# Index staging in the edge-gather loop of a two-layer GCN kernel: when SP may refill the stage buffers

A Trainium2 kernel in raw Bass, reviewed for correctness before it was run.

## The reference

~~~python
import numpy as np
import jax
import jax.numpy as jnp
def _softmax(x, axis=-1):
    return jax.nn.softmax(x, axis=axis)
def _gelu(x):
    return jax.nn.gelu(x, approximate=True)
def _silu(x):
    return jax.nn.silu(x)
def _sigmoid(x):
    return jax.nn.sigmoid(x)
def _layernorm(x, axis=-1, eps=1e-05):
    m = jnp.mean(x, axis=axis, keepdims=True)
    v = jnp.var(x, axis=axis, keepdims=True)
    return (x - m) / jnp.sqrt(v + eps)
def _scatter_add(tgt, idx, src, axis=0):
    return tgt.at[idx].add(src)
def _segment_sum(src, seg, n):
    return jax.ops.segment_sum(src, seg, n)
kernel_name = 'mk_gnn_resnorm_d1_gnn_r8_cd370e'
def setup_inputs(seed: int=0):
    np.random.seed(seed)
    _w = jnp.asarray
    def _rec_inputs():
        import jax
        import jax.numpy as jnp
        _gk = jax.random.key(seed)
        x = -0.0001394 + 0.9999 * jax.random.normal(jax.random.fold_in(_gk, 1), (6250, 768), jnp.float32)
        _s = jax.random.randint(jax.random.fold_in(_gk, 2), (50000,), 0, 6250, jnp.int32)
        _d = jax.random.randint(jax.random.fold_in(_gk, 3), (50000,), 0, 6250, jnp.int32)
        _loop = jnp.arange(6250, dtype=jnp.int32)
        src = jnp.concatenate([_s, _d, _loop])
        dst = jnp.concatenate([_d, _s, _loop])
        _o = jnp.argsort(dst, stable=True)
        src = src[_o]
        dst = dst[_o]
        edge_weight = jax.random.uniform(jax.random.fold_in(_gk, 12), (106250,), jnp.float32, 0.0, 0.999998)
        return (x, src, dst, edge_weight)
    x, src, dst, edge_weight = _rec_inputs()
    def _L0_gnn_setup():
        import jax, jax.numpy as jnp
        import numpy as np
        N = 6250
        E = 62500
        D = 768
        H = 256
        R = 32
        def _gcn(x, W, b, row, col, ew):
            x = x @ W
            n = x.shape[0]
            deg = jax.ops.segment_sum(ew, col, num_segments=n) + 1.0
            dinv = jax.lax.rsqrt(deg)
            norm = dinv[row] * ew * dinv[col]
            agg = jax.ops.segment_sum(norm[:, None] * x[row], col, num_segments=n)
            return agg + (dinv * dinv)[:, None] * x + b
        key = jax.random.key(seed)
        ks = jax.random.split(key, 8)
        d = D // R
        w = lambda k, sh: jax.random.normal(k, sh, jnp.float32) * 0.05
        return {'x': jax.random.normal(ks[0], (N, D), jnp.float32), 'edge_index': jax.random.randint(ks[1], (2, E), 0, N), 'edge_weight': jax.random.uniform(ks[2], (E,), jnp.float32), 'Wd': w(ks[3], (D, d)), 'bd': jnp.zeros((d,), jnp.float32), 'Wu': w(ks[4], (d, D)), 'bu': jnp.zeros((D,), jnp.float32), 'W1': w(ks[5], (D, H)), 'b1': jnp.zeros((H,), jnp.float32), 'W2': w(ks[6], (H, D)), 'b2': jnp.zeros((D,), jnp.float32)}
    _L0_gnn_all = _L0_gnn_setup()
    _L0_gnn_in = {k: v for k, v in _L0_gnn_all.items() if k in ('Wd', 'bd', 'Wu', 'bu', 'W1', 'b1', 'W2', 'b2')}
    del _L0_gnn_all
    return {'x': x, 'src': src, 'dst': dst, 'edge_weight': edge_weight, 'L0_gnn_Wd': _L0_gnn_in['Wd'], 'L0_gnn_bd': _L0_gnn_in['bd'], 'L0_gnn_Wu': _L0_gnn_in['Wu'], 'L0_gnn_bu': _L0_gnn_in['bu'], 'L0_gnn_W1': _L0_gnn_in['W1'], 'L0_gnn_b1': _L0_gnn_in['b1'], 'L0_gnn_W2': _L0_gnn_in['W2'], 'L0_gnn_b2': _L0_gnn_in['b2']}
def reference(x, src, dst, edge_weight, L0_gnn_Wd, L0_gnn_bd, L0_gnn_Wu, L0_gnn_bu, L0_gnn_W1, L0_gnn_b1, L0_gnn_W2, L0_gnn_b2):
    import jax
    import jax.numpy as jnp
    def _L0_gnn_ref(x, edge_index, edge_weight, Wd, bd, Wu, bu, W1, b1, W2, b2):
        import jax, jax.numpy as jnp
        import numpy as np
        N = 6250
        E = 62500
        D = 768
        H = 256
        R = 32
        def _gcn(x, W, b, row, col, ew):
            x = x @ W
            n = x.shape[0]
            deg = jax.ops.segment_sum(ew, col, num_segments=n) + 1.0
            dinv = jax.lax.rsqrt(deg)
            norm = dinv[row] * ew * dinv[col]
            agg = jax.ops.segment_sum(norm[:, None] * x[row], col, num_segments=n)
            return agg + (dinv * dinv)[:, None] * x + b
        h = jax.nn.relu(x @ Wd + bd) @ Wu + bu + x
        row, col = (edge_index[0], edge_index[1])
        h = jax.nn.relu(_gcn(h, W1, b1, row, col, edge_weight))
        h = _gcn(h, W2, b2, row, col, edge_weight)
        return h
    edge_index = jnp.stack([src, dst])
    x = _layernorm(x + _L0_gnn_ref(x, edge_index, edge_weight, L0_gnn_Wd, L0_gnn_bd, L0_gnn_Wu, L0_gnn_bu, L0_gnn_W1, L0_gnn_b1, L0_gnn_W2, L0_gnn_b2), axis=-1)
    return x
_drawn_inputs = setup_inputs
def setup_inputs(seed=0):
    import zlib
    import numpy as np
    out = dict(_drawn_inputs(seed))
    spreads = {'L0_gnn_bd': (0.0, 0.8),
     'L0_gnn_bu': (0.0, 0.1),
     'L0_gnn_b1': (0.0, 0.1),
     'L0_gnn_b2': (0.0, 0.1)}
    factors = {'L0_gnn_Wd': 3.261}
    for name, (base, spread) in spreads.items():
        noise = np.random.default_rng([zlib.crc32(name.encode()), seed]).standard_normal(out[name].shape)
        drawn = base * np.exp(spread * noise) if base else spread * noise
        out[name] = jnp.asarray(drawn.astype(out[name].dtype))
    for name, factor in factors.items():
        out[name] = (out[name] * factor).astype(out[name].dtype)
    return out
~~~

## The kernel before

This version failed with a data race:

~~~text
RaceCondition: Single-core race (core 0)
WRITE(idx_stage0) without proper synchronization with prior op READ(idx_stage0) that updates landed0 to 16, but this WRITE only waited on landed0 >= 0. The current op is SDMA packets on HWDGE queue of SP (qSPDynamicHW) engines 0,1,2,3,4,5,6,7,8,9,10,11,12,13,14,15 (#72 on engine 0).
Prior Instruction I-275 :  PL DMACopy out=[dt.float32@gathered_set:[[4096, 128], [1, 256]]] in=[dt.float32@tab0_set:[[256, 6272], [1, 256]], dt.int32@idx_stage0_set:[[8, 128], [1, 1]], R[Pool_last_index_273]] queue=qPoolDynamic mode=Copy oob_is_err=True cce_op=AluOpType.bypass single_packet=False ant_dge_precooked=False  update:S[landed0]+=16
Current Instruction I-149 :  SP DMACopy out=[dt.int32@idx_stage0_set:[[8, 128], [1, 8]], R64[SP_bcreg0_lo:SP_bcreg0_hi]] in=[dt.int32@src_half_set:R[SP_tmp_147][[8, 128], [1, 8]], R64[SP_bcreg0_lo:SP_bcreg0_hi]] queue=qSPDynamicHW mode=Copy oob_is_err=True cce_op=AluOpType.bypass single_packet=False ant_dge_precooked=True  update:S[idx_in0]+=16
~~~

~~~python
from contextlib import ExitStack
import concourse.bass as bass
from concourse import mybir
F32 = mybir.dt.float32
I32 = mybir.dt.int32
ALU = mybir.AluOpType
ACT = mybir.ActivationFunctionType
AX = mybir.AxisListType
P = 128
N, D, H, R = 6250, 768, 256, 24
E = 106250
TILES = -(-N // P)
DK = D // P
HK = H // P
GC = 4
BG = 4
BC = GC * BG
CHUNKS = -(-E // (P * BC)) * BC
GROUPS = CHUNKS // GC
BLOCKS = CHUNKS // BC
HALF = BC // 2
ZW = H + R
XR = 4
DEG = CHUNKS // TILES + 1
LOOP_TILES = TILES // XR * XR
DEG_LAST = CHUNKS - LOOP_TILES * DEG
REC, R_XC, R_TD, R_T0 = 12, 0, 5, 8
EPS = 1e-5
LAYERS = 2
def gcn_kernel(nc, xT, x_rows, src_half, dst_cols, ew_cols, dst_blocks, w1d, wuT, bd, w2, b1, b2,
               tab, plan_d, first_d, out):
    ctx = ExitStack()
    with ctx:
        def sb(name, shape, dt=F32):
            return ctx.enter_context(nc.sbuf_tensor(name, shape, dt))
        def ps(name, shape):
            return ctx.enter_context(nc.psum_tensor(name, shape, F32))
        def sem(name):
            return ctx.enter_context(nc.semaphore(name))
        acc = sb("acc", [P, TILES, H])
        gathered = sb("gathered", [P, BC, H])
        sel = sb("sel", [P, 2, GC, P])
        sel_x = sb("sel_x", [P, GC, P])
        local_x = sb("local_x", [P, GC])
        idx_stage = [sb(f"idx_stage{h}", [P, HALF], I32) for h in range(2)]
        iota_i = sb("iota_i", [P, P], I32)
        iota = sb("iota", [P, P])
        ident = sb("ident", [P, P])
        dst_i = sb("dst_i", [P, CHUNKS], I32)
        hi_i = sb("hi_i", [P, CHUNKS], I32)
        dst_f = sb("dst_f", [P, CHUNKS])
        hi = sb("hi", [P, CHUNKS])
        lo = sb("lo", [P, CHUNKS])
        local = sb("local", [P, CHUNKS + GC])
        ew = sb("ew", [P, CHUNKS + GC])
        first_b = sb("first_b", [P, GROUPS])
        dblk_i = sb("dblk_i", [BLOCKS, BC * P], I32)
        dblk = sb("dblk", [BLOCKS, BC * P])
        reach = sb("reach", [BLOCKS, 2, BG])
        reach_i = sb("reach_i", [BLOCKS, 2, BG], I32)
        reach_t = sb("reach_t", [BLOCKS, 2, BG])
        row_t = sb("row_t", [1, BLOCKS, 2, BG])
        extra = sb("extra", [1, GROUPS])
        zeros_r = sb("zeros_r", [1, GROUPS])
        xc = sb("xc", [1, GROUPS + 1])
        suffix = sb("suffix", [1, 2, 2 * 64])
        plan_f = sb("plan_f", [1, BLOCKS, REC])
        plan = sb("plan", [1, BLOCKS, REC], I32)
        xt = sb("xt", [P, XR, DK, P])
        w1d_s = sb("w1d_s", [P, DK, ZW])
        wuT_s = sb("wuT_s", [P, DK, R + 1])
        wu1 = sb("wu1", [R + 1, H])
        bd_s = sb("bd_s", [R, 1])
        w2_s = sb("w2_s", [P, HK, D])
        b1_s = sb("b1_s", [P, H])
        b2_s = sb("b2_s", [P, D])
        down = sb("down", [P, R])
        act_t = sb("act_t", [R + 1, P])
        one_lo = sb("one_lo", [P, 2, DEG, P])
        one_hi = sb("one_hi", [P, 2, DEG, TILES])
        deg1 = sb("deg1", [P, TILES])
        root = sb("root", [P, TILES])
        newt = sb("newt", [P, TILES])
        dinv = sb("dinv", [P, TILES])
        vbuf = sb("vbuf", [P, H])
        abuf = sb("abuf", [P, H])
        aT = sb("aT", [P, HK, P])
        xbuf = sb("xbuf", [P, D])
        rbuf = sb("rbuf", [P, D])
        obuf = sb("obuf", [P, D])
        stats = sb("stats", [P, 2, 6])
        mv = sb("mv", [P, 2])
        var = sb("var", [P, 1])
        std = sb("std", [P, 1])
        rstd = sb("rstd", [P, 1])
        fix = sb("fix", [P, 1])
        shift = sb("shift", [P, 1])
        pm = [ps(f"pm{i}", [P, 512]) for i in range(2)]
        px = ps("px", [P, 512])
        pT = ps("pT", [P, 512])
        pdeg = ps("pdeg", [P, 512])
        po = ps("po", [P, 2, 512])
        edges_in, blocks_in, w_in, small_in, w2_in = map(sem, ("edges_in", "blocks_in", "w_in", "small_in", "w2_in"))
        xt_in = [sem(f"xt_in{i}") for i in range(XR)]
        iota_ready, ones_ready, ident_ready = map(sem, ("iota_ready", "ones_ready", "ident_ready"))
        z_ready, down_ready, down_T, act_ready, h_ready, z_out = map(
            sem, ("z_ready", "down_ready", "down_T", "act_ready", "h_ready", "z_out"))
        wu1_mm, wu1_ready = sem("wu1_mm"), sem("wu1_ready")
        hot, hot_hi, deg_step = sem("hot"), sem("hot_hi"), sem("deg_step")
        reach_ready, reach_out, row_in, first_in, plan_ready = map(
            sem, ("reach_ready", "reach_out", "row_in", "first_in", "plan_ready"))
        deg_ready, root_ready, dinv_ready = sem("deg_ready"), sem("root_ready"), sem("dinv_ready")
        y1_dve, y1_act, tab1_out = sem("y1_dve"), sem("y1_act"), sem("tab1_out")
        dve = sem("dve")
        pool_own = sem("pool_own")
        idx_in = [sem(f"idx_in{h}") for h in range(2)]
        idx_used = [sem(f"idx_used{h}") for h in range(2)]
        landed = [sem(f"landed{q}") for q in range(BC)]
        chunk_used, sel_ready, group_added = sem("chunk_used"), sem("sel_ready"), sem("group_added")
        selx_ready = [sem(f"selx_ready{l}") for l in range(LAYERS)]
        extra_mm = [sem(f"extra_mm{l}") for l in range(LAYERS)]
        v_ready, y2_ready, tab2_out = sem("v_ready"), sem("y2_ready"), sem("tab2_out")
        a_ready, a_T, aT_ready, out_mm, x_in, r_ready = map(
            sem, ("a_ready", "a_T", "aT_ready", "out_mm", "x_in", "r_ready"))
        var_ready, std_ready, ln_ready, o_ready, stored = map(
            sem, ("var_ready", "std_ready", "ln_ready", "o_ready", "stored"))
        block = ctx.enter_context(nc.Block())
        def record(eng, b, lo_, n, top):
            return [eng.value_load(plan[0:1, bass.ds(b, 1), lo_ + i], min_val=0, max_val=top) for i in range(n)]
        def tiles_done(eng, b):
            return record(eng, b, R_TD, 2, TILES)
        @block.sync
        def _(sp):
            sp.dma_start(dst_i[:, :], dst_cols).then_inc(edges_in, 16)
            sp.dma_start(ew[:, :], ew_cols).then_inc(edges_in, 16)
            sp.dma_start(w1d_s[:, :, :], w1d).then_inc(w_in, 16)
            sp.dma_start(wuT_s[:, :, :], wuT).then_inc(w_in, 16)
            sp.dma_start(bd_s[:, :], bd).then_inc(w_in, 16)
            for i in range(XR):
                sp.dma_start(xt[:, i, :, :], xT[i]).then_inc(xt_in[i], 16)
            sp.dma_start(dblk_i[:, :], dst_blocks).then_inc(blocks_in, 16)
            sp.dma_start(b1_s[:, :], b1).then_inc(small_in, 16)
            sp.dma_start(b2_s[:, :], b2).then_inc(small_in, 16)
            sp.dma_start(w2_s[:, :, :], w2).then_inc(w2_in, 16)
            for h in range(2):
                sp.dma_start(idx_stage[h][:, :], src_half[h]).then_inc(idx_in[h], 16)
            sp.wait_ge(reach_ready, 1)
            sp.dma_start(plan_d, reach_t[:, :, :]).then_inc(reach_out, 16)
            sp.dma_start(first_d, reach_t[:, 0, :]).then_inc(reach_out, 16)
            sp.wait_ge(reach_out, 32)
            sp.dma_start(row_t[:, :, :, :], plan_d.rearrange("(o b) r g -> o b r g", o=1)).then_inc(row_in, 16)
            sp.dma_start(first_b[:, :], first_d.rearrange("b g -> (b g)").partition_broadcast(P)).then_inc(first_in, 16)
            with sp.Fori(0, LOOP_TILES // XR - 1) as it:
                for i in range(XR):
                    sp.wait_ge(z_ready, it * XR + (i + 1))
                    sp.dma_start(xt[:, i, :, :], xT[bass.ds(it * XR + (XR + i), 1)].rearrange("o p k n -> p (o k) n")).then_inc(xt_in[i], 16)
            for t in range(LOOP_TILES, TILES):
                sp.wait_ge(z_ready, t - XR + 1)
                sp.dma_start(xt[:, t % XR, :, :], xT[t]).then_inc(xt_in[t % XR], 16)
            for n, (who, t0, t1) in enumerate(Y1_PARTS):
                sp.wait_ge(y1_dve if who == "dve" else y1_act, 1 + sum(w == who for w, _, _ in Y1_PARTS[:n]))
                sp.dma_start(tab[0][t0 * P:t1 * P, :].rearrange("(t p) h -> p t h", p=P), acc[:, t0:t1, :]).then_inc(tab1_out, 16)
            sp.dma_start(xbuf[:, :], x_rows[0:P, :]).then_inc(x_in, 16)
            for layer in range(LAYERS):
                if layer:
                    for h in range(2):
                        sp.wait_ge(idx_used[h], layer * BLOCKS)
                        sp.dma_start(idx_stage[h][:, :], src_half[h]).then_inc(idx_in[h], 16)
                with sp.Fori(1, BLOCKS) as b:
                    for h in range(2):
                        sp.wait_ge(idx_used[h], b + layer * BLOCKS)
                        sp.dma_start(idx_stage[h][:, :], src_half[bass.ds(b * 2 + h, 1)].rearrange("o p c -> (o p) c")).then_inc(idx_in[h], 16)
        @block.gpsimd
        def _(pool):
            pool.iota(iota_i[:, :], pattern=[[1, P]], base=0, channel_multiplier=0).then_inc(pool_own, 1)
            pool.memset(ident[:, :], 0.0).then_inc(pool_own, 1)
            pool.wait_ge(pool_own, 2)
            pool.affine_select(out=ident[:, :], in_=ident[:, :], compare_op=ALU.not_equal, fill=1.0,
                               base=0, pattern=[[-1, P]], channel_multiplier=1).then_inc(ident_ready, 1)
            pool.tensor_copy(iota[:, :], iota_i[:, :]).then_inc(iota_ready, 1)
            pool.wait_ge(iota_ready, 1)
            pool.wait_ge(edges_in, 32)
            def weigh(n, c0, par, chunks):
                w = one_hi[:, par, 0:chunks, :]
                pool.wait_ge(hot, n + 1)
                pool.nop(nofuse=True)
                pool.tensor_tensor(w, w, ew[:, bass.ds(c0, chunks)].unsqueeze(2).broadcast_to([P, chunks, TILES]),
                                   ALU.mult).then_inc(hot_hi, 1)
            with pool.Fori(0, LOOP_TILES // XR) as it:
                for i in range(XR):
                    weigh(it * XR + i, (it * XR + i) * DEG, i % 2, DEG)
            weigh(LOOP_TILES, LOOP_TILES * DEG, LOOP_TILES % 2, DEG_LAST)
            for layer in range(LAYERS):
                if layer == 0:
                    pool.wait_ge(tab1_out, 16 * len(Y1_PARTS))
                else:
                    pool.wait_ge(tab2_out, 16 * TILES)
                with pool.Fori(0, BLOCKS) as b:
                    for q in range(BC):
                        if q % GC == 0:
                            pool.wait_ge(idx_in[q // HALF], (b + (1 + layer * BLOCKS)) * 16)
                            pool.wait_ge(chunk_used, b * BC + (q + GC + layer * CHUNKS))
                            pool.nop(nofuse=True)
                        pool.indirect_dma_start(
                            out=gathered[:, q, :], out_offset=None, in_=tab[layer],
                            in_offset=bass.IndirectOffsetOnAxis(idx_stage[q // HALF][:, q % HALF:q % HALF + 1], 0),
                            engine_sem=idx_used[q // HALF] if q % HALF == HALF - 1 else None,
                        ).then_inc(landed[q], 16)
        @block.tensor
        def _(pe):
            mm = nc.tensor.matmul
            pe.sem_inc(chunk_used, BC)
            pe.wait_ge(w_in, 48)
            for k in range(DK):
                last = mm(pT[0:R + 1, 0:H], wuT_s[:, k, :], w1d_s[:, k, 0:H], start=k == 0, stop=k == DK - 1)
            last.then_inc(wu1_mm, 1)
            pe.wait_ge(ones_ready, 1)
            mm(pdeg[:, 0:TILES], sel_x[:, 0, :], sel_x[:, 1, 0:TILES], start=True, stop=True)
            def degrees(par, c0, c1):
                for c in range(c0, c1):
                    last = mm(pdeg[:, 0:TILES], one_lo[:, par, c, :], one_hi[:, par, c, :], start=False, stop=True,
                              skip_group_check=True)
                return last
            def tile_product(t, i, chunks, round_):
                z = pm[i % 2]
                pe.wait_ge(xt_in[i], round_ * 16)
                pe.wait_ge(z_out, t + 1)
                for k in range(DK):
                    last = mm(z[:, 0:ZW], xt[:, i, k, :], w1d_s[:, k, :], start=k == 0, stop=k == DK - 1)
                last.then_inc(z_ready, 1)
                pe.wait_ge(hot_hi, t + 1)
                degrees(i % 2, 0, chunks // 2)
                pe.wait_ge(down_ready, t + 1)
                nc.tensor.transpose(px[0:R, 0:P], down[:, :], ident[:, :]).then_inc(down_T, 1)
                degrees(i % 2, chunks // 2, chunks).then_inc(deg_step, 1)
                pe.wait_ge(act_ready, t + 1)
                mm(z[:, 0:H], act_t[:, :], wu1[:, :], start=False, stop=True, skip_group_check=True).then_inc(h_ready, 1)
            pe.wait_ge(wu1_ready, 1)
            pe.wait_ge(ident_ready, 1)
            with pe.Fori(0, LOOP_TILES // XR) as it:
                for i in range(XR):
                    tile_product(it * XR + i, i, DEG, it + 1)
            tile_product(LOOP_TILES, 0, DEG_LAST, LOOP_TILES // XR + 1)
            pe.wait_ge(plan_ready, 1)
            pe.wait_ge(w2_in, 16)
            for layer in range(LAYERS):
                with pe.Fori(0, BLOCKS) as b:
                    x = record(pe, b, R_XC, BG + 1, GROUPS * TILES)
                    t_from, t_to = tiles_done(pe, b)
                    for k in range(BG):
                        with pe.If(x[k] < x[k + 1]):
                            with pe.Fori(x[k], x[k + 1]) as w:
                                for j in range(GC):
                                    pe.wait_ge(landed[k * GC + j], (b + (1 + layer * BLOCKS)) * 16)
                                pe.wait_ge(selx_ready[layer], w + 1)
                                for j in range(GC):
                                    last = mm(px[:, 0:H], sel_x[:, j, :], gathered[:, k * GC + j, :], start=j == 0, stop=j == GC - 1)
                                last.then_inc(extra_mm[layer], 1)
                        g = b * BG + (k + layer * GROUPS)
                        pe.wait_ge(group_added, g + 1)
                        pe.wait_ge(sel_ready, g + 1)
                        for j in range(GC):
                            q = k * GC + j
                            pe.wait_ge(landed[q], (b + (1 + layer * BLOCKS)) * 16)
                            mm(pm[k % 2][:, 0:H], sel[:, k % 2, j, :], gathered[:, q, :], start=j == 0, stop=j == GC - 1).then_inc(chunk_used, 1)
                    if layer == 1:
                        with pe.If(t_from < t_to):
                            with pe.Fori(t_from, t_to) as t:
                                pe.wait_ge(a_ready, t + 1)
                                nc.tensor.transpose(pT[:, 0:P], abuf[:, 0:P], ident[:, :])
                                nc.tensor.transpose(pT[:, P:2 * P], abuf[:, P:2 * P], ident[:, :]).then_inc(a_T, 1)
                                pe.wait_ge(aT_ready, t + 1)
                                for n in range(2):
                                    for k in range(HK):
                                        last = mm(po[:, n, 0:D // 2], aT[:, k, :], w2_s[:, k, n * (D // 2):(n + 1) * (D // 2)],
                                                  start=k == 0, stop=k == HK - 1)
                                last.then_inc(out_mm, 1)
        @block.scalar
        def _(act):
            A = nc.scalar.activation
            act.sem_inc(z_out, 2)
            act.sem_inc(y2_ready, 1)
            act.sem_inc(o_ready, 1)
            act.wait_ge(wu1_mm, 1)
            A(wu1[:, :], pT[0:R + 1, 0:H], ACT.Copy).then_inc(wu1_ready, 1)
            act.wait_ge(ones_ready, 2)
            def tile_out(t, par):
                z = pm[par]
                act.wait_ge(z_ready, t + 1)
                A(down[:, :], z[:, H:ZW], ACT.Copy).then_inc(down_ready, 1)
                act.wait_ge(down_T, t + 1)
                A(act_t[0:R, :], px[0:R, 0:P], ACT.Relu, bias=bd_s[:, :]).then_inc(act_ready, 1)
                act.wait_ge(h_ready, t + 1)
                act.nop(nofuse=True)
                A(acc[:, bass.ds(t, 1), :].rearrange("p o h -> p (o h)"), z[:, 0:H], ACT.Copy).then_inc(z_out, 1)
            with act.Fori(0, LOOP_TILES // XR) as it:
                for i in range(XR):
                    tile_out(it * XR + i, i % 2)
            tile_out(LOOP_TILES, 0)
            act.wait_ge(deg_ready, 1)
            A(root[:, :], deg1[:, :], ACT.Sqrt).then_inc(root_ready, 1)
            act.wait_ge(dinv_ready, 1)
            for who, t0, t1 in Y1_PARTS:
                if who == "act":
                    for t in range(t0, t1):
                        last = A(acc[:, t, :], acc[:, t, :], ACT.Copy, scale=dinv[:, t:t + 1])
                    last.then_inc(y1_act, 1)
            act.wait_ge(plan_ready, 1)
            with act.Fori(0, BLOCKS) as b:
                t_from, t_to = tiles_done(act, b)
                with act.If(t_from < t_to):
                    with act.Fori(t_from, t_to) as t:
                        y = acc[:, bass.ds(t, 1), :].rearrange("p o h -> p (o h)")
                        act.wait_ge(v_ready, t + 1)
                        act.nop(nofuse=True)
                        A(y, vbuf[:, :], ACT.Relu, scale=dinv[:, bass.ds(t, 1)]).then_inc(y2_ready, 1)
                        act.wait_ge(y2_ready, t + 2)
                        act.dma_start(tab[1][bass.ds(t * P, P), :], y).then_inc(tab2_out, 16)
            with act.Fori(0, BLOCKS) as b:
                t_from, t_to = tiles_done(act, b)
                with act.If(t_from < t_to):
                    with act.Fori(t_from, t_to) as t:
                        act.wait_ge(a_T, t + 1)
                        A(aT[:, :, :].rearrange("p k n -> p (k n)"), pT[:, 0:H], ACT.Copy).then_inc(aT_ready, 1)
                        act.wait_ge(r_ready, t + 1)
                        act.dma_start(xbuf[:, :], x_rows[bass.ds((t + 1) * P, P), :]).then_inc(x_in, 16)
                        act.wait_ge(var_ready, t + 1)
                        A(std[:, :], var[:, :], ACT.Sqrt).then_inc(std_ready, 1)
                        act.wait_ge(ln_ready, t + 1)
                        A(obuf[:, :], rbuf[:, :], ACT.Identity, bias=shift[:, :], scale=rstd[:, :]).then_inc(o_ready, 1)
                        act.wait_ge(o_ready, t + 2)
                        act.dma_start(out[bass.ds(t * P, P), :], obuf[:, :]).then_inc(stored, 16)
                        act.wait_ge(stored, (t + 1) * 16)
            act.wait_ge(stored, 16 * TILES)
            act.wait_ge(x_in, 16 * (TILES + 1))
        @block.vector
        def _(v):
            V = nc.vector
            own = [0]
            def link(ins):
                own[0] += 1
                ins.then_inc(dve, 1)
                v.wait_ge(dve, own[0])
            V.memset(sel_x[:, :, :], 0.0).then_inc(ones_ready, 1)
            V.memset(act_t[:, :], 1.0).then_inc(ones_ready, 1)
            v.sem_inc(group_added, 2)
            v.wait_ge(edges_in, 32)
            link(V.tensor_single_scalar(hi_i[:, :], dst_i[:, :], 7, ALU.arith_shift_right))
            link(V.tensor_copy(hi[:, :], hi_i[:, :]))
            link(V.tensor_copy(dst_f[:, :], dst_i[:, :]))
            link(V.scalar_tensor_tensor(out=lo[:, :], in0=hi[:, :], scalar=-float(P), in1=dst_f[:, :], op0=ALU.mult, op1=ALU.add))
            v.wait_ge(iota_ready, 1)
            v.sem_inc(deg_step, 2)
            def hots(n, c0, par, chunks):
                v.wait_ge(deg_step, n + 1)
                for to, part, width in ((one_lo, lo, P), (one_hi, hi, TILES)):
                    last = V.tensor_tensor(to[:, par, 0:chunks, :], iota[:, 0:width].unsqueeze(1).broadcast_to([P, chunks, width]),
                                           part[:, bass.ds(c0, chunks)].unsqueeze(2).broadcast_to([P, chunks, width]), ALU.is_equal)
                last.then_inc(hot, 1)
            def reach_of_groups():
                v.wait_ge(blocks_in, 16)
                link(V.tensor_copy(dblk[:, :], dblk_i[:, :]))
                groups = dblk[:, :].rearrange("b (g e) -> b g e", g=BG)
                link(V.tensor_reduce(reach[:, 0, :], groups, AX.X, ALU.min))
                link(V.tensor_reduce(reach[:, 1, :], groups, AX.X, ALU.max))
                link(V.tensor_copy(reach_i[:, :, :], reach[:, :, :]))
                link(V.tensor_single_scalar(reach_i[:, :, :], reach_i[:, :, :], 7, ALU.arith_shift_right))
                V.tensor_copy(reach_t[:, :, :], reach_i[:, :, :]).then_inc(reach_ready, 1)
            def make_plan():
                v.wait_ge(row_in, 16)
                rows = row_t[:, :, :, :]
                t0 = rows[:, :, 0, :]
                link(V.tensor_sub(extra[:, :].rearrange("o (b g) -> o b g", g=BG), rows[:, :, 1, :], t0))
                link(V.memset(zeros_r[:, :], 0.0))
                link(V.memset(xc[:, 0:1], 0.0))
                link(V.tensor_tensor_scan(xc[:, 1:GROUPS + 1], extra[:, :], zeros_r[:, :], 0.0, ALU.add, ALU.add))
                link(V.memset(suffix[:, :, :], float(TILES)))
                link(V.tensor_reduce(suffix[:, 0, 0:BLOCKS], t0, AX.X, ALU.min))
                for s in range(6):
                    a, b_ = suffix[:, s % 2, :], suffix[:, 1 - s % 2, :]
                    link(V.tensor_tensor(b_[:, 0:64], a[:, 0:64], a[:, 1 << s:64 + (1 << s)], ALU.min))
                link(V.memset(plan_f[:, :, :], 0.0))
                for k in range(BG):
                    V.tensor_copy(plan_f[:, :, R_XC + k], xc[:, 0:GROUPS].rearrange("o (b g) -> o b g", g=BG)[:, :, k])
                link(V.tensor_copy(plan_f[:, :, R_XC + BG], xc[:, 1:GROUPS + 1].rearrange("o (b g) -> o b g", g=BG)[:, :, BG - 1]))
                V.tensor_copy(plan_f[:, 1:BLOCKS, R_TD], suffix[:, 0, 1:BLOCKS])
                link(V.tensor_copy(plan_f[:, :, R_TD + 1], suffix[:, 0, 1:BLOCKS + 1]))
                link(V.tensor_copy(plan_f[:, :, R_T0:R_T0 + BG], t0))
                V.tensor_copy(plan[:, :, :], plan_f[:, :, :]).then_inc(plan_ready, 1)
                v.wait_ge(first_in, 16)
                link(V.scalar_tensor_tensor(
                    out=local[:, 0:CHUNKS].rearrange("p (g c) -> p g c", c=GC),
                    in0=first_b[:, :].unsqueeze(2).broadcast_to([P, GROUPS, GC]), scalar=-float(P),
                    in1=dst_f[:, :].rearrange("p (g c) -> p g c", c=GC), op0=ALU.mult, op1=ALU.add))
                link(V.tensor_copy(local[:, CHUNKS:CHUNKS + GC], local[:, 0:GC]))
            for t in range(2):
                hots(t, t * DEG, t % 2, DEG)
            reach_of_groups()
            for t in range(2, XR):
                hots(t, t * DEG, t % 2, DEG)
            make_plan()
            with v.Fori(1, LOOP_TILES // XR) as it:
                for i in range(XR):
                    hots(it * XR + i, (it * XR + i) * DEG, i % 2, DEG)
            hots(LOOP_TILES, LOOP_TILES * DEG, LOOP_TILES % 2, DEG_LAST)
            v.wait_ge(deg_step, TILES + 2)
            V.tensor_scalar(deg1[:, :], pdeg[:, 0:TILES], 1.0, None, ALU.add).then_inc(deg_ready, 1)
            v.wait_ge(root_ready, 1)
            link(V.reciprocal(root[:, :], root[:, :]))
            link(V.tensor_mul(newt[:, :], root[:, :], root[:, :]))
            link(V.tensor_mul(newt[:, :], newt[:, :], deg1[:, :]))
            link(V.tensor_scalar(newt[:, :], newt[:, :], -0.5, 1.5, ALU.mult, ALU.add))
            V.tensor_mul(dinv[:, :], root[:, :], newt[:, :]).then_inc(dinv_ready, 1)
            v.wait_ge(dinv_ready, 1)
            v.wait_ge(z_out, TILES + 2)
            for who, t0, t1 in Y1_PARTS:
                if who == "dve":
                    V.tensor_mul(acc[:, t0:t1, :], acc[:, t0:t1, :],
                                 dinv[:, t0:t1].unsqueeze(2).broadcast_to([P, t1 - t0, H])).then_inc(y1_dve, 1)
            def one_hots(out_, at, c0):
                for j in range(GC):
                    last = V.tensor_scalar(out_[:, j, :], iota[:, :], at[j], ew[:, bass.ds(c0 + j, 1)], ALU.is_equal, ALU.mult)
                return last
            def group_sel(g, c0, par):
                v.wait_ge(chunk_used, g * GC + (BC - GC))
                one_hots(sel[:, par], [local[:, bass.ds(c0 + j, 1)] for j in range(GC)], c0).then_inc(sel_ready, 1)
            def acc_at(t):
                return acc[:, bass.ds(t, 1), :].rearrange("p o h -> p (o h)")
            v.wait_ge(small_in, 32)
            v.wait_ge(tab1_out, 16 * len(Y1_PARTS))
            group_sel(0, 0, 0)
            for layer in range(LAYERS):
                if layer:
                    v.wait_ge(tab2_out, 16 * TILES)
                with v.Fori(0, BLOCKS) as b:
                    x = record(v, b, R_XC, BG + 1, GROUPS * TILES)
                    t_from, t_to = tiles_done(v, b)
                    first = record(v, b, R_T0, BG, TILES - 1)
                    for k in range(BG):
                        c0 = b * BC + k * GC
                        g = b * BG + (k + layer * GROUPS)
                        with v.If(x[k] < x[k + 1]):
                            V.tensor_copy(local_x[:, :], local[:, bass.ds(c0, GC)])
                            with v.Fori(x[k], x[k + 1]) as w:
                                V.tensor_scalar(local_x[:, :], local_x[:, :], float(P), None, ALU.subtract)
                                one_hots(sel_x, [local_x[:, j:j + 1] for j in range(GC)], c0).then_inc(selx_ready[layer], 1)
                                v.wait_ge(extra_mm[layer], w + 1)
                                t = nc.s_assert_within(first[k] + (w - x[k]) + 1, 1, TILES - 1)
                                V.tensor_tensor(acc_at(t), acc_at(t), px[:, 0:H], ALU.add)
                        group_sel(g + 1, c0 + GC, (k + 1) % 2)
                        v.wait_ge(chunk_used, g * GC + (GC + BC))
                        V.tensor_tensor(acc_at(first[k]), acc_at(first[k]), pm[k % 2][:, 0:H], ALU.add).then_inc(group_added, 1)
                    with v.If(t_from < t_to):
                        with v.Fori(t_from, t_to) as t:
                            scale = dinv[:, bass.ds(t, 1)]
                            if layer == 0:
                                v.wait_ge(y2_ready, t + 1)
                                V.scalar_tensor_tensor(out=vbuf[:, :], in0=acc_at(t), scalar=scale, in1=b1_s[:, :],
                                                       op0=ALU.mult, op1=ALU.add).then_inc(v_ready, 1)
                            else:
                                V.tensor_scalar(abuf[:, :], acc_at(t), scale, None, ALU.mult).then_inc(a_ready, 1)
                                v.wait_ge(x_in, (t + 1) * 16)
                                V.tensor_add(xbuf[:, :], xbuf[:, :], b2_s[:, :])
                                v.wait_ge(out_mm, t + 1)
                                v.wait_ge(o_ready, t + 1)
                                V.tensor_tensor(rbuf[:, :].rearrange("p (n c) -> p n c", n=2), xbuf[:, :].rearrange("p (n c) -> p n c", n=2),
                                                po[:, :, 0:D // 2], ALU.add).then_inc(r_ready, 1)
                                for n in range(2):
                                    V.bn_stats(stats[:, n, :], rbuf[:, n * (D // 2):(n + 1) * (D // 2)])
                                V.bn_aggr(mv[:, :], stats[:, :, :].rearrange("p n s -> p (n s)"))
                                V.tensor_scalar(var[:, :], mv[:, 1:2], EPS, None, ALU.add).then_inc(var_ready, 1)
                                v.wait_ge(std_ready, t + 1)
                                V.reciprocal(rstd[:, :], std[:, :])
                                V.tensor_mul(fix[:, :], rstd[:, :], rstd[:, :])
                                V.tensor_mul(fix[:, :], fix[:, :], var[:, :])
                                V.tensor_scalar(fix[:, :], fix[:, :], -0.5, 1.5, ALU.mult, ALU.add)
                                V.tensor_mul(rstd[:, :], rstd[:, :], fix[:, :])
                                V.scalar_tensor_tensor(out=shift[:, :], in0=mv[:, 0:1], scalar=-1.0, in1=rstd[:, :],
                                                       op0=ALU.mult, op1=ALU.mult).then_inc(ln_ready, 1)
Y1_PARTS = [("dve", 0, 7), ("act", 28, 35), ("dve", 7, 14), ("dve", 14, 21), ("act", 35, 42), ("dve", 21, 28), ("act", 42, 49)]
def kernel(x, src, dst, edge_weight, L0_gnn_Wd, L0_gnn_bd, L0_gnn_Wu, L0_gnn_bu, L0_gnn_W1, L0_gnn_b1, L0_gnn_W2, L0_gnn_b2):
    import numpy as np
    import concourse.bacc as bacc
    from concourse.bass_utils import run_bass_kernel_spmd
    x, src, dst, ew = (np.asarray(a) for a in (x, src, dst, edge_weight))
    Wd, bd, Wu, bu, W1, b1, W2, b2 = (np.asarray(a) for a in (
        L0_gnn_Wd, L0_gnn_bd, L0_gnn_Wu, L0_gnn_bu, L0_gnn_W1, L0_gnn_b1, L0_gnn_W2, L0_gnn_b2))
    more = CHUNKS * P - E
    src = np.pad(src, (0, more))
    dst = np.pad(dst, (0, more), constant_values=N - 1)
    ew = np.pad(ew, (0, more))
    ew_c = ew.reshape(CHUNKS, P).T
    x_pad = np.pad(x, ((0, (TILES + 1) * P - N), (0, 0)))
    def rows(w):
        return w.reshape(-1, P, w.shape[1]).transpose(1, 0, 2)
    arrays = {
        "xT": x_pad[:TILES * P].reshape(TILES, P, DK, P).transpose(0, 3, 2, 1),
        "x_rows": x_pad,
        "src_half": src.reshape(CHUNKS // HALF, HALF, P).transpose(0, 2, 1),
        "dst_cols": dst.reshape(CHUNKS, P).T,
        "ew_cols": np.concatenate([ew_c, ew_c[:, :GC]], axis=1),
        "dst_blocks": dst.reshape(BLOCKS, BC * P),
        "w1d": rows(np.concatenate([W1, Wd], axis=1)),
        "wuT": rows(np.concatenate([Wu, bu[None]], axis=0).T),
        "bd": bd[:, None],
        "w2": rows(W2),
        "b1": np.broadcast_to(b1, (P, H)),
        "b2": np.broadcast_to(b2, (P, D)),
    }
    arrays = {k: np.ascontiguousarray(a) for k, a in arrays.items()}
    nc = bacc.Bacc("TRN2", target_bir_lowering=False, num_devices=1)
    aps = [nc.dram_tensor(k, a.shape, mybir.dt.from_np(a.dtype), kind="ExternalInput").ap() for k, a in arrays.items()]
    tab = [nc.dram_tensor(f"tab{i}", (TILES * P, H), F32, kind="Internal").ap() for i in range(LAYERS)]
    plan_d = nc.dram_tensor("plan_d", (BLOCKS, 2, BG), F32, kind="Internal").ap()
    first_d = nc.dram_tensor("first_d", (BLOCKS, BG), F32, kind="Internal").ap()
    out = nc.dram_tensor("out", (TILES * P, D), F32, kind="ExternalOutput").ap()
    gcn_kernel(nc, *aps, tab, plan_d, first_d, out)
    r = run_bass_kernel_spmd(nc, [arrays], core_ids=[0])
    return r.results[0]["out"][:N]
~~~

## The change

The kernel streams source-node indices into two half-block buffers, `idx_stage[0]` and `idx_stage[1]`, and Pool uses them for indirect gathers into `gathered`. SP now refills a half only after all eight gathers that read it have landed, by waiting on each `landed[q]` of that half. The separate `idx_used` semaphores and the `engine_sem` argument are removed. The rest of the aggregation pipeline stays as it was.

~~~diff
--- before.py
+++ after.py
@@ -113,9 +113,8 @@
         y1_dve, y1_act, tab1_out = sem("y1_dve"), sem("y1_act"), sem("tab1_out")
         dve = sem("dve")
         pool_own = sem("pool_own")
         idx_in = [sem(f"idx_in{h}") for h in range(2)]
-        idx_used = [sem(f"idx_used{h}") for h in range(2)]
         landed = [sem(f"landed{q}") for q in range(BC)]
         chunk_used, sel_ready, group_added = sem("chunk_used"), sem("sel_ready"), sem("group_added")
         selx_ready = [sem(f"selx_ready{l}") for l in range(LAYERS)]
         extra_mm = [sem(f"extra_mm{l}") for l in range(LAYERS)]
@@ -163,13 +162,15 @@
             sp.dma_start(xbuf[:, :], x_rows[0:P, :]).then_inc(x_in, 16)
             for layer in range(LAYERS):
                 if layer:
                     for h in range(2):
-                        sp.wait_ge(idx_used[h], layer * BLOCKS)
+                        for q in range(h * HALF, (h + 1) * HALF):
+                            sp.wait_ge(landed[q], layer * BLOCKS * 16)
                         sp.dma_start(idx_stage[h][:, :], src_half[h]).then_inc(idx_in[h], 16)
                 with sp.Fori(1, BLOCKS) as b:
                     for h in range(2):
-                        sp.wait_ge(idx_used[h], b + layer * BLOCKS)
+                        for q in range(h * HALF, (h + 1) * HALF):
+                            sp.wait_ge(landed[q], (b + layer * BLOCKS) * 16)
                         sp.dma_start(idx_stage[h][:, :], src_half[bass.ds(b * 2 + h, 1)].rearrange("o p c -> (o p) c")).then_inc(idx_in[h], 16)
         @block.gpsimd
         def _(pool):
             pool.iota(iota_i[:, :], pattern=[[1, P]], base=0, channel_multiplier=0).then_inc(pool_own, 1)
@@ -203,9 +204,8 @@
                             pool.nop(nofuse=True)
                         pool.indirect_dma_start(
                             out=gathered[:, q, :], out_offset=None, in_=tab[layer],
                             in_offset=bass.IndirectOffsetOnAxis(idx_stage[q // HALF][:, q % HALF:q % HALF + 1], 0),
-                            engine_sem=idx_used[q // HALF] if q % HALF == HALF - 1 else None,
                         ).then_inc(landed[q], 16)
         @block.tensor
         def _(pe):
             mm = nc.tensor.matmul
~~~

## The check

The check is the build for the chip, then a run in the instruction-level simulator with its race detector on. The run must end, and the outputs must be finite and agree with the reference within bounds. The ways it can end:

A. it passes
B. a data race: two accesses to the same memory (SBUF, PSUM or DRAM) that nothing orders, a PSUM bank conflict among them
C. a semaphore race: a wait that different increments can meet, or an increment or clear that is not ordered with a wait and can change what the wait sees
D. deadlock or hang: instructions wait on each other for ever, whether the build finds the cycle, the simulator stops, or the run times out
E. NaN or inf turns up in an output or on the way
F. wrong values: finite, but they differ from the reference by more than the check allows
G. a read of memory that was never written or still holds another tile's data, or an access out of bounds
H. the build refuses the kernel: no space, an operand or instruction that the hardware rules do not allow, or a check of the builder such as low-precision accumulation
I. the chip stops the program with an error

## The review, before the run

**Sizes.** CHUNKS = 832, BLOCKS = 52, GROUPS = 208, HALF = 8, TILES = 49, DEG = 17, DEG_LAST = 16.

**The changed wait.** The reported pair was SP's write of `idx_stage0` against a gather read that completes on `landed0`. SP now waits `landed[q] >= (b + layer * BLOCKS) * 16` for q = 0..7 (h = 0) or 8..15 (h = 1). These are exactly the readers of that half. Before the refill for block b, each `landed[q]` has received b + 52·layer gathers of 16, so every wait is exact and reachable. At the layer boundary the value is 52·16 = 832, which layer 0 supplies in full.

**Semaphore ambiguity.** The next increment of `landed[q]` needs Pool past `idx_in[q // HALF] >= (b + 1 + layer * BLOCKS) * 16`. SP supplies that only after its own wait. One gather per `landed[q]` is in flight, so a partial count of a later one cannot meet an earlier wait. PE's wait on the same semaphore is protected by `chunk_used`.

**Deadlock.** SP needs only landed gathers. Pool needs `idx_in` and `chunk_used`, and SP never waits on PE here. Layer 1's first refill needs only layer 0's gathers, while Pool holds at `tab2_out`. No cycle.

**`gathered`.** Pool waits for `b*16 + q + 4 + 832*layer`. PE seeds 16 and adds one per main matmul, so this is exactly the consumption of the same four slots one block earlier. Extra matmuls come before the main ones in PE order. Safe.

**`sel`, `pm`.** DVE builds group g+1 at `chunk_used >= 4g+16`, when group g-1 has left that parity. PE writes `pm` for group g at `group_added >= g+1`; with the seed of 2, group g-2 has been added. BG and GROUPS are even, so parity survives blocks and layers. Columns 832..835 of `local` and `ew` are padded for the look-ahead.

**`sel_x`, `px`.** These are guarded by `selx_ready` and `extra_mm`, counted by the global w. PE's next write to `px` follows a `selx_ready` raised after DVE's earlier read in program order.

**Tile completion.** `t_to` is the minimum first tile of all later blocks, with sentinel 49. The ranges cover 0..48 once, so `tab2_out` reaches 784.

**`vbuf`, `acc`.** `y2_ready` seeded with 1 protects `vbuf`. DVE waits for all of `tab2_out` before layer 1 changes `acc`.

**Output stage.** `abuf` is protected by `out_mm`, `rbuf` by `o_ready`, `xbuf` by `r_ready` then `x_in`, and `obuf` by `stored`. `x_in` ends at 50·16; the last read touches rows 6272..6399, which `x_pad` has. SP's single `x_in` increment is observed by DVE before ACT can issue another.

**PSUM.** Seven banks are used. Concurrent PE and DVE accesses fall in different `pm` banks.

**Numerics.** All fp32; the self term is the initial `acc`; padding edges have weight 0; the square root gets a Newton step. Padded node rows have degree 1 and stay finite.

**Build.** The earlier version built and ran into the first gathers. The edit adds only waits of a form that PE and SP already use.

**Least trust.** The DVE loops have no self-waits. `local_x` is copied, decremented and used as a pointer scalar back to back. The `bn_stats`, `bn_aggr`, `var` chain and the `rstd`, `fix` chain do the same. Consecutive adds into `acc_at(first[k])` rest only on `chunk_used`, which does not imply the previous add.

Setup code wraps such pairs in `link`. The Trainium skill's VectorE perf modes page says that the drain does not make a same-engine read-after-write safe. The old run stopped too early to show whether the detector objects to these pairs. If it does, the first hit is group 1's add to `acc` tile 0, whose prior writer raised `group_added` to 3. The rest of the loop is counted so exactly that these omissions look like deliberate reliance on DVE order, but no line closes the question.

A 0.60, B 0.24, C 0.03, D 0.04, E 0.01, F 0.04, G 0.01, H 0.02, I 0.01

Forecast: A.

## The result

The version failed with a data race.

~~~text
RaceCondition: Single-core race (core 0)
READ(acc) without proper synchronization with prior op WRITE(acc) which is DVE instruction #153, but this READ is only synchronized with DVE instructions through #152.
Prior Instruction I-1915 : DVE TensorTensor out=[dt.float32@acc_set:R[DVE_tmp_1920][[12544, 128], [1, 256]]] in=[dt.float32@acc_set:R[DVE_tmp_1920][[12544, 128], [1, 256]], dt.float32@pm0_set:[[512, 128], [1, 256]]] op=AluOpType.add  update:S[group_added]++1
Current Instruction I-2008 : DVE TensorTensor out=[dt.float32@acc_set:R[DVE_tmp_2013][[12544, 128], [1, 256]]] in=[dt.float32@acc_set:R[DVE_tmp_2013][[12544, 128], [1, 256]], dt.float32@pm1_set:[[512, 128], [1, 256]]] op=AluOpType.add  update:S[group_added]++1
~~~

## The repair

A later version passed the same check. Against the failing version:

~~~diff
--- before.py
+++ after.py
@@ -111,7 +111,7 @@
             sem, ("reach_ready", "reach_out", "row_in", "first_in", "plan_ready"))
         deg_ready, root_ready, dinv_ready = sem("deg_ready"), sem("root_ready"), sem("dinv_ready")
         y1_dve, y1_act, tab1_out = sem("y1_dve"), sem("y1_act"), sem("tab1_out")
-        dve = sem("dve")
+        dve, ln_step = sem("dve"), sem("ln_step")
         pool_own = sem("pool_own")
         idx_in = [sem(f"idx_in{h}") for h in range(2)]
         landed = [sem(f"landed{q}") for q in range(BC)]
@@ -424,6 +424,9 @@
             def group_sel(g, c0, par):
                 v.wait_ge(chunk_used, g * GC + (BC - GC))
                 one_hots(sel[:, par], [local[:, bass.ds(c0 + j, 1)] for j in range(GC)], c0).then_inc(sel_ready, 1)
+            def step(t, n, ins):
+                ins.then_inc(ln_step, 1)
+                v.wait_ge(ln_step, t * 8 + (n + 1))
             def acc_at(t):
                 return acc[:, bass.ds(t, 1), :].rearrange("p o h -> p (o h)")
             v.wait_ge(small_in, 32)
@@ -441,15 +444,20 @@
                         g = b * BG + (k + layer * GROUPS)
                         with v.If(x[k] < x[k + 1]):
                             V.tensor_copy(local_x[:, :], local[:, bass.ds(c0, GC)])
+                            v.drain()
                             with v.Fori(x[k], x[k + 1]) as w:
                                 V.tensor_scalar(local_x[:, :], local_x[:, :], float(P), None, ALU.subtract)
+                                v.drain()
                                 one_hots(sel_x, [local_x[:, j:j + 1] for j in range(GC)], c0).then_inc(selx_ready[layer], 1)
                                 v.wait_ge(extra_mm[layer], w + 1)
                                 t = nc.s_assert_within(first[k] + (w - x[k]) + 1, 1, TILES - 1)
                                 V.tensor_tensor(acc_at(t), acc_at(t), px[:, 0:H], ALU.add)
+                            v.drain()
                         group_sel(g + 1, c0 + GC, (k + 1) % 2)
                         v.wait_ge(chunk_used, g * GC + (GC + BC))
+                        v.wait_ge(group_added, g + 2)
                         V.tensor_tensor(acc_at(first[k]), acc_at(first[k]), pm[k % 2][:, 0:H], ALU.add).then_inc(group_added, 1)
+                    v.wait_ge(group_added, b * BG + (BG + 2 + layer * GROUPS))
                     with v.If(t_from < t_to):
                         with v.Fori(t_from, t_to) as t:
                             scale = dinv[:, bass.ds(t, 1)]
@@ -460,21 +468,22 @@
                             else:
                                 V.tensor_scalar(abuf[:, :], acc_at(t), scale, None, ALU.mult).then_inc(a_ready, 1)
                                 v.wait_ge(x_in, (t + 1) * 16)
-                                V.tensor_add(xbuf[:, :], xbuf[:, :], b2_s[:, :])
+                                step(t, 0, V.tensor_add(xbuf[:, :], xbuf[:, :], b2_s[:, :]))
                                 v.wait_ge(out_mm, t + 1)
                                 v.wait_ge(o_ready, t + 1)
                                 V.tensor_tensor(rbuf[:, :].rearrange("p (n c) -> p n c", n=2), xbuf[:, :].rearrange("p (n c) -> p n c", n=2),
                                                 po[:, :, 0:D // 2], ALU.add).then_inc(r_ready, 1)
-                                for n in range(2):
-                                    V.bn_stats(stats[:, n, :], rbuf[:, n * (D // 2):(n + 1) * (D // 2)])
-                                V.bn_aggr(mv[:, :], stats[:, :, :].rearrange("p n s -> p (n s)"))
+                                v.wait_ge(r_ready, t + 1)
+                                V.bn_stats(stats[:, 0, :], rbuf[:, 0:D // 2])
+                                step(t, 1, V.bn_stats(stats[:, 1, :], rbuf[:, D // 2:D]))
+                                step(t, 2, V.bn_aggr(mv[:, :], stats[:, :, :].rearrange("p n s -> p (n s)")))
                                 V.tensor_scalar(var[:, :], mv[:, 1:2], EPS, None, ALU.add).then_inc(var_ready, 1)
                                 v.wait_ge(std_ready, t + 1)
-                                V.reciprocal(rstd[:, :], std[:, :])
-                                V.tensor_mul(fix[:, :], rstd[:, :], rstd[:, :])
-                                V.tensor_mul(fix[:, :], fix[:, :], var[:, :])
-                                V.tensor_scalar(fix[:, :], fix[:, :], -0.5, 1.5, ALU.mult, ALU.add)
-                                V.tensor_mul(rstd[:, :], rstd[:, :], fix[:, :])
+                                step(t, 3, V.reciprocal(rstd[:, :], std[:, :]))
+                                step(t, 4, V.tensor_mul(fix[:, :], rstd[:, :], rstd[:, :]))
+                                step(t, 5, V.tensor_mul(fix[:, :], fix[:, :], var[:, :]))
+                                step(t, 6, V.tensor_scalar(fix[:, :], fix[:, :], -0.5, 1.5, ALU.mult, ALU.add))
+                                step(t, 7, V.tensor_mul(rstd[:, :], rstd[:, :], fix[:, :]))
                                 V.scalar_tensor_tensor(out=shift[:, :], in0=mv[:, 0:1], scalar=-1.0, in1=rstd[:, :],
                                                        op0=ALU.mult, op1=ALU.mult).then_inc(ln_ready, 1)
 Y1_PARTS = [("dve", 0, 7), ("act", 28, 35), ("dve", 7, 14), ("dve", 14, 21), ("act", 35, 42), ("dve", 21, 28), ("act", 42, 49)]
~~~

## Which parts matter

Each of these was run through the same check:

- only the part of the repair at lines 450 to 453 (from `group_sel(g + 1, c0 + GC, (k + 1) % 2)`) of the failing version: failed with a data race ("RaceCondition: Single-core race (core 0) / READ(local_x) without proper synchronization with prior op WRITE(local_x) which is DVE instruction #169, but this READ is only synchronized with DVE instructions through #168. / Prior Instruction I-1799 : DVE TensorCopy out=[dt.float32@local_x_set:[[4, 128], [1, 4]]] in=[dt.float32@local_set:R[DVE_tmp_1804][[836, 128], [1, 4]]] ")
- the repair without its part at lines 444 to 446 (from `with v.Fori(x[k], x[k + 1]) as w:`) of the failing version: failed with a data race ("RaceCondition: Single-core race (core 0) / READ(local_x) without proper synchronization with prior op WRITE(local_x) which is DVE instruction #169, but this READ is only synchronized with DVE instructions through #168. / Prior Instruction I-1799 : DVE TensorCopy out=[dt.float32@local_x_set:[[4, 128], [1, 4]]] in=[dt.float32@local_set:R[DVE_tmp_1804][[836, 128], [1, 4]]] ")
- the repair without its part at lines 463 to 463 (from `V.tensor_add(xbuf[:, :], xbuf[:, :], b2_s[:, :])`) of the failing version: failed with a data race ("RaceCondition: Single-core race (core 0) / READ(xbuf) without proper synchronization with prior op WRITE(xbuf) which is DVE instruction #1622, but this READ is only synchronized with DVE instructions through #1621. / Prior Instruction I-2870 : DVE TensorTensor wait:S[x_in]>=R[DVE_tmp_2867] out=[dt.float32@xbuf_set:[[768, 128], [1, 768]]] in=[dt.float32@xbuf_set:[[768, 128], [1, 768]], dt.float32@b2_s_set:[[768, 128], [1, 768]]] op=AluOpType.add ")
- the repair without its part at lines 468 to 477 (from `for n in range(2):`) of the failing version: failed with a data race ("RaceCondition: Single-core race (core 0) / READ(rbuf) without proper synchronization with prior op WRITE(rbuf) which is DVE instruction #1623, but this READ is only synchronized with DVE instructions through #1622. / Prior Instruction I-2878 : DVE TensorTensor wait:S[o_ready]>=R[DVE_tmp_2865] out=[dt.float32@rbuf_set:[[768, 128], [1, 768]]] in=[dt.float32@xbuf_set:[[768, 128], [1, 768]], dt.float32@po_set:[[1024, 128], [512, 2], [1, 384]]] op=AluOpType.add  update:S[r_ready]++1")
- only the part of the repair at lines 114 to 114 (from `dve = sem("dve")`) of the failing version: failed with a data race, as before
- only the part of the repair at lines 444 to 446 (from `with v.Fori(x[k], x[k + 1]) as w:`) of the failing version: failed with a data race, as before

## Why

**The fault.** DVE adds each group into the accumulator with `V.tensor_tensor(acc_at(first[k]), acc_at(first[k]), pm[k % 2][:, 0:H], ALU.add).then_inc(group_added, 1)`. The next group's add may read the same `acc` tile. In the reported pair, no wait on DVE covers the previous add's completion. The wait directly in front of the add is `v.wait_ge(chunk_used, g * GC + (GC + BC))`; the one in `group_sel` is on the same semaphore at a lower count.

**The numbers in the message.** Count the DVE instructions.

- Setup through `make_plan` gives 44.
- The remaining `hots` give 88 + 2 = 90, to 134.
- `deg1` and the `dinv` chain give 6, to 140.
- Four DVE Y1 parts reach 144, and `group_sel(0, 0, 0)` reaches 148.

In block 0, if groups 0 and 1 have no extra tile, `group_sel` for group 1 is #149 to #152 and group 0's add is #153. `group_sel` for group 2 is #154 to #157, and group 1's add is #158. The message's `pm0` and then `pm1` agree.

Before #158 DVE waits for `chunk_used` ≥ 1·4 + 20 = 24, which is the seed of 16 plus the eight matmuls of groups 0 and 1. PE starts group 1 on `sel_ready` ≥ 2, which #152 raised. It also waits for `group_added` ≥ 2, which the seed `v.sem_inc(group_added, 2)` already meets. So that wait carries knowledge of DVE through #152 and not of #153, as the message says.

**Relation to the change.** None of these lines was edited. The earlier version had them too, but its run stopped at the `idx_stage0` race. The passing version keeps the new `landed` waits, so the staging change itself stands.

**What removes it.** The repair puts `v.wait_ge(group_added, g + 2)` before the add. The seed of 2 plus g completed adds is exactly g + 2. The increment sits on the producing add, so this is a real completion wait, a cure and not a silencing. With only the part at lines 450 to 453, the reported race is gone and the run stops later. That part also holds a `v.drain()` after the extra loop and a wait on `group_added` after the block's four groups, before the finished tiles are read. The three were not run apart.

**Further faults of the same kind.** They show once the first is gone.

- `local_x` is copied and at once decremented. The partial repair reports writer #169, synchronized through #168. If block 0 has no extra tiles and finishes none, its last add is #168 and #169 is the first copy in block 1. Leaving out lines 444 to 446 gives the same race. That part holds two drains; the message names the copy, so it bears on the first.
- Without line 463's `step`, the read of `xbuf` races with the add of `b2_s`.
- Without lines 468 to 477, the read of `rbuf` races with its add.

The part at line 114 only declares `ln_step`; alone it changes nothing. Lines 444 to 446 alone fail as before, because their drains stand inside the `v.If` for extra tiles, which is not taken between these two adds.

**Not settled.** The runs do not show whether each of the seven `step` calls after line 463's, the second drain inside the loop, the drain after it or the wait at the block's end is needed on its own.

## On a chip

No chip run is shown. The Trainium skill's page on VectorE perf modes measured stale same-engine reads with no semaphore between consecutive DVE ops, but found that one intervening op removed them, and the reported pair has four (#154 to #157), so harm from that pair is doubtful. The version's back-to-back cases, above all `local_x` decremented and then used at once as a pointer scalar by `one_hots`, resemble the page's measured stale case closely and could give wrong values.

## The review in hindsight

The review named the cause and the exact pair, "group 1's add to `acc` tile 0, whose prior writer raised `group_added` to 3", yet forecast A. It also saw that `chunk_used` "does not imply the previous add".

The step that went wrong is "these omissions look like deliberate reliance on DVE order". That took the careful counting elsewhere as evidence about this place. It left the question open, although the review cited the rule that the drain after a DVE op does not make a same-engine read-after-write safe.

The code pointed the other way. Setup wraps plain elementwise chains such as `link(V.tensor_mul(newt[:, :], root[:, :], root[:, :]))`, and DVE waits on its own `dinv_ready` before it uses `dinv`. In the aggregation loop `group_added` is waited on only by PE, two groups behind because of the seed. Tracing the value 24 back to `sel_ready` ≥ 2 shows that the wait stops one instruction short of the add.

The conclusions on the edited `landed` waits, their counts and the absence of a deadlock were right; the passing version keeps those lines.

## What to carry to other kernels

When a change clears one race, check every unchanged pair behind it, because the earlier run stopped before reaching them. For each DVE instruction that reads what an earlier DVE instruction wrote, look for a completion wait that covers the writer, such as one on its own increment, or a drain between them; issue order did not satisfy the detector even with four instructions between. When the only wait goes through another engine, trace which DVE instruction released that engine, since it may lie before the writer.
